# A change to a kernel

A Trainium2 kernel in raw Bass for eight cores. Each change is traced through the code before it is run; then its result is given, and at the end why.

## The inputs

From the reference program:

~~~python
kernel_name = 'mk_xattn_seq_d2_seqx_r8_94ce6d'
~~~

The reference program's inputs, by name, type and shape, before any split over the cores:

~~~text
x: float32 [4, 256, 256]
ctx_2048: float32 [4, 256, 256]
mask_BxS2_bf1: bool [4, 256]
L0_xattn_Wq: float32 [256, 256]
L0_xattn_Wk: float32 [256, 256]
L0_xattn_Wv: float32 [256, 256]
L0_xattn_Wo: float32 [256, 256]
L0_xattn_ln_gamma: float32 [256]
L0_xattn_ln_beta: float32 [256]
L0_xattn_gate: float32 [1]
L1_xattn_ln1_scale: float32 [256]
L1_xattn_ln1_offset: float32 [256]
L1_xattn_wq1: float32 [256, 2048]
L1_xattn_bq1: float32 [2048]
L1_xattn_wk1: float32 [256, 2048]
L1_xattn_bk1: float32 [2048]
L1_xattn_wv1: float32 [256, 2048]
L1_xattn_bv1: float32 [2048]
L1_xattn_wo1: float32 [2048, 256]
L1_xattn_bo1: float32 [256]
L1_xattn_bias_k1: float32 [1, 1, 16, 128]
L1_xattn_bias_v1: float32 [1, 1, 16, 128]
L1_xattn_ln2_scale: float32 [256]
L1_xattn_ln2_offset: float32 [256]
L1_xattn_wq2: float32 [256, 2048]
L1_xattn_bq2: float32 [2048]
L1_xattn_wk2: float32 [256, 2048]
L1_xattn_bk2: float32 [2048]
L1_xattn_wv2: float32 [256, 2048]
L1_xattn_bv2: float32 [2048]
L1_xattn_wo2: float32 [2048, 256]
L1_xattn_bo2: float32 [256]
L1_xattn_bias_k2: float32 [1, 1, 16, 128]
L1_xattn_bias_v2: float32 [1, 1, 16, 128]
L1_xattn_ln_mlp_scale: float32 [256]
L1_xattn_ln_mlp_offset: float32 [256]
L1_xattn_w_fc1: float32 [256, 1024]
L1_xattn_b_fc1: float32 [1024]
L1_xattn_w_fc2: float32 [1024, 256]
L1_xattn_b_fc2: float32 [256]
~~~

## The kernel

This version passes the check below. Parts that the changes do not touch are left out, as marked.

~~~python
from contextlib import ExitStack
import numpy as np
import concourse.bass as bass
from concourse import mybir
from concourse.alu_op_type import AluOpType as ALU
ACT = mybir.ActivationFunctionType
F32 = mybir.dt.float32
F32R = mybir.dt.float32r
U8 = mybir.dt.uint8
AX_X = mybir.AxisListType.X
P = 128
CORES = 8
BATCH, SEQ, HID = 4, 256, 256
QH = BATCH * SEQ // CORES // P
assert QH == 1
KT = HID // P
TT = SEQ // P
HEADS = 16
EPS = 1e-5
HD0 = HID // HEADS
SLOT0 = 32
HT0 = P // HD0
# ... lines 23 to 26 left out
LAYERS = 2
HD = 128
SCALE = float(HD) ** -0.5
QUAD = 4
QW = QUAD * HD
QUADS = LAYERS * HEADS // QUAD
LQ = HEADS // QUAD
PAIRS = LAYERS * HEADS // 2
LP = HEADS // 2
TOK = SEQ + 1
KW = SEQ + 2
FF = 1024
FT = FF // P
WARM_UP = 10
VSLOTS = 4
PT_SLOTS = 4
WSLOTS = 2
W2_AT, W2_PARTS = 10, 4
C_LN = 0
NORMS = 4
C_GATE = C_LN + NORMS * 2 * KT
C_B1 = C_GATE + 1
C_OWN = C_B1 + FT
C_BQ = C_OWN + G0_PAIR
C_BK = C_BQ + LAYERS * HEADS
C_BIASK = C_BK + LAYERS * HEADS
C_BIASV = C_BIASK + LAYERS * HEADS
C_END = C_BIASV + LAYERS * HEADS
G0 = HEADS // 2
V, K, Q, A = "V", "K", "Q", "A"
GATED_FILL = {1: [(V, 0, 0)], 2: [(V, 0, 1)], 3: [(K, 0)], 4: [(K, 1)], 5: [(V, 1, 0)], 6: [(V, 1, 1)], 7: [(K, 2)],
              8: [(K, 3)], 9: [(V, 2, 0)]}
END_FILL = [
# ... lines 60 to 63 left out
STEP_FILL = {
# ... lines 65 to 67 left out
BETA_AT = {2: -8, 3: -5, 4: 0, 5: 1, 6: 7, 7: 9}
GATED_AT = -(G0 + 3)
ACT_HI = {-12: [(V, 0, 0), (V, 0, 1)], -11: [(K, 0, 0)], -10: [(K, 0, 1)], -9: [(V, 1, 0)], -8: [(V, 1, 1)],
# ... lines 71 to 75 left out
POOL_LO = {-12: [(V, 0, 1)], -11: [(K, 0, 0)], -10: [(K, 0, 1)], -9: [(V, 1, 0)],
# ... lines 77 to 95 left out
RING = projection_order()
RING_AT = {item: i for i, item in enumerate(RING)}
RING_BANKS = 3
def build_program(nc, x_rows, x_t, ctx_rows, ctx_t, mask_rows, cols, ident_in, w0q, w0k, w0v, w0o,
                  wv, wk, wq, wo, bv_rows, out_rows, w1, w2, out):
    with ExitStack() as ctx:
        def sb(name, shape, dt=F32, on=ctx):
            return on.enter_context(nc.sbuf_tensor(name, shape, dt))
        def sem(name):
            return ctx.enter_context(nc.semaphore(name))
        sc = ctx.enter_context(nc.psum_tensor("sc", [P, 2, 512], F32))
        pt_ps = ctx.enter_context(nc.psum_tensor("pt_ps", [P, 512], F32))
        a_ps = ctx.enter_context(nc.psum_tensor("a_ps", [P, 512], F32))
        o_ps = ctx.enter_context(nc.psum_tensor("o_ps", [P, 512], F32))
        ring = [ctx.enter_context(nc.psum_tensor(f"ring{i}", [P, 512], F32)) for i in range(RING_BANKS)]
        def ring_bank(item):
            return ring[RING_AT[item] % RING_BANKS]
        prm = sb("prm", [P, C_END])
        ident = sb("ident", [P, P])
        x = sb("x", [P, HID])
        xb = sb("xb", [P, HID])
        xn = sb("xn", [P, HID])
        zero, eps = sb("zero", [P, P]), sb("eps", [P, 1])
        hT = sb("hT", [P, KT, P])
        rows_b = sb("rows_b", [P, LAYERS + 1, HID])
        ln_st, ln_mv = sb("ln_st", [P, TT, 6]), sb("ln_mv", [P, TT, 2])
        ln_sd, ln_rstd = sb("ln_sd", [P, TT]), sb("ln_rstd", [P, TT])
        ct_raw = sb("ct_raw", [P, KT, SEQ])
        ctxH, ctxL = sb("ctxH", [P, KT, SEQ], F32R), sb("ctxL", [P, KT, SEQ], F32R)
        unread = sb("unread", [P, 2 * NORMS])
        told = sb("told", [P, 2])
        nb, sm, rs = sb("nb", [P, 2, 2]), sb("sm", [P, 2, 2]), sb("rs", [P, 2, 2])
        pr = sb("pr", [P, 2, 2, KW])
        pt = sb("pt", [P, PT_SLOTS, 512])
        wv_raw, wk_raw, wq_raw = [sb(n, [P, 2, KT * QW]) for n in ("wv_raw", "wk_raw", "wq_raw")]
        wo_raw = sb("wo_raw", [P, QUAD * HID])
        wvH, wvL = sb("wvH", [P, WSLOTS, KT, QW], F32R), sb("wvL", [P, WSLOTS, KT, QW], F32R)
        wkH, wkL = sb("wkH", [P, WSLOTS, KT, QW], F32R), sb("wkL", [P, WSLOTS, KT, QW], F32R)
        woH, woL = sb("woH", [P, 2, QUAD, HID], F32R), sb("woL", [P, 2, QUAD, HID], F32R)
        bv_s, beta_s = sb("bv_s", [QUADS, 2, QW]), sb("beta_s", [QUADS, QW])
        beta = sb("beta", [P, 2, QW])
        beta_rows = nc.dram_tensor("beta_rows", (QUADS, QW), F32).ap()
        kb_d = sb("kb_d", [P, LAYERS * HEADS])
        kb_s = sb("kb_s", [P, LAYERS * HEADS])
        kbH, kbL = sb("kbH", [P, LAYERS * HEADS], F32R), sb("kbL", [P, LAYERS * HEADS], F32R)
        qH, qL = sb("qH", [P, 2, 2, P], F32R), sb("qL", [P, 2, 2, P], F32R)
        kH, kL = sb("kH", [P, VSLOTS, QUAD, KW], F32R), sb("kL", [P, VSLOTS, QUAD, KW], F32R)
        v = sb("v", [P, VSLOTS, TT, QW])
        a_last = sb("a_last", [P, 2, P])
# ... lines 145 to 160 left out
        w1_s = sb("w1_s", [P, KT, FF])
        w2_s, w2H, w2L = sb("w2_s", [P, FT, HID]), sb("w2H", [P, FT, HID], F32R), sb("w2L", [P, FT, HID], F32R)
        gel = wq_raw[:, 0].rearrange("p (f q) -> p f q", q=P)
        gelH, gelL = [t[:, 0].rearrange("p k (f q) -> p (k f) q", q=P) for t in (wvH, wvL)]
        res = sb("res", [P, HID])
        d_crows = [sem(f"d_crows{t}") for t in range(TT)]
        d_xt, d_w0q, d_prm, d_ident, d_w0k, d_w0v, d_w0o = [
            sem("d_" + n) for n in ("xt", "w0q", "prm", "ident", "w0k", "w0v", "w0o")]
        d_ct, d_mask, d_x, d_rows, d_w1, d_w2, d_out = [
            sem("d_" + n) for n in ("ct", "mask", "x", "rows", "w1", "w2", "out")]
        d_wv, d_wk, d_wq, d_beta = [[sem(f"d_{n}{i}") for i in range(2)] for n in ("wv", "wk", "wq", "beta")]
        d_bv, d_rows_out = sem("d_bv"), sem("d_rows_out")
        d_wo = [sem(f"d_wo{h}") for h in range(2)]
        c_hi, c_lo = sem("c_hi"), sem("c_lo")
        wv_hi, wv_lo, wk_hi, wk_lo = [
            [sem(f"{n}{i}") for i in range(WSLOTS)] for n in ("wv_hi", "wv_lo", "wk_hi", "wk_lo")]
        wo_hi, wo_lo = sem("wo_hi"), sem("wo_lo")
        beta_done, kb_diff, kb_scaled, kb_hi, kb_lo, kb_in = [
            sem(n) for n in ("beta_done", "kb_diff", "kb_scaled", "kb_hi", "kb_lo", "kb_in")]
        ln_stat, ln_agg, ln_dev, ln_rs, ln_xn, ln_tr, ln_aff = [
            sem(n) for n in ("ln_stat", "ln_agg", "ln_dev", "ln_rs", "ln_xn", "ln_tr", "ln_aff")]
        consts = sem("consts")
        q0_mm, q0m_hi, q0m_lo, k0_mm, k0_hi, k0_lo, v0_mm, v0_zero, v0_cp = [
            sem(n) for n in ("q0_mm", "q0m_hi", "q0m_lo", "k0_mm", "k0_hi", "k0_lo",
                             "v0_mm", "v0_zero", "v0_cp")]
        mask_s, mask_ready, gate_t, a0_cp, o0_mm = [
            sem(n) for n in ("mask_s", "mask_ready", "gate_t", "a0_cp", "o0_mm")]
        s_mm, s_max, s_exp, s_rs, s_norm, t_mm, pt_cp, pv_mm = [
            sem(n) for n in ("s_mm", "s_max", "s_exp", "s_rs", "s_norm", "t_mm", "pt_cp", "pv_mm")]
        a_hi, a_lo, o_mm, x_add, xb_add = [sem(n) for n in ("a_hi", "a_lo", "o_mm", "x_add", "xb_add")]
        q_mm, q_hi, q_lo, k_mm, k_hi, k_lo, v_mm, v_add = [
            sem(n) for n in ("q_mm", "q_hi", "q_lo", "k_mm", "k_hi", "k_lo", "v_mm", "v_add")]
        f1_mm, f1_gelu, w2_hi, w2_lo, gel_hi, gel_lo, f2_mm, f2_add = [
            sem(n) for n in ("f1_mm", "f1_gelu", "w2_hi", "w2_lo", "gel_hi", "gel_lo", "f2_mm", "f2_add")]
        as_f32 = lambda ap: ap.bitcast(F32)
        def w2_part(tile, i):
            f = FT // W2_PARTS
            return tile[:, i * f:(i + 1) * f, :]
        def context_bank(kt):
            return (ring_bank("LN0"), pt_ps)[kt]
        def gated_head(k, h):
            return k // 2 * HG0 + k % 2 + 2 * h
        def three_passes(pe, dst, lhs, rhs, first, last):
            pe.matmul(dst, lhs[0], rhs[0], start=first, stop=False)
            pe.matmul(dst, lhs[0], rhs[1], start=False, stop=False)
            return pe.matmul(dst, lhs[1], rhs[0], start=False, stop=last)
# ... lines 207 to 220 left out
        def split_count(n, halves):
            return n // WSLOTS * 2 + halves
        def heads_bank(p, h):
            hh = h if p == PAIRS - 1 else p % 2 * 2 + h
            return (ring_bank((A, p)) if p == PAIRS - 1 else a_ps)[:, hh * P:(hh + 1) * P]
        def half(ap, h):
            return ap[:, h * 512:(h + 1) * 512]
        def flat(ap):
            return ap.rearrange("p a b -> p (a b)")
        block = ctx.enter_context(nc.Block())
        @block.sync
        def _(sp):
            def load_wv(n):
                if n >= 2:
                    sp.wait_ge(wv_hi[(n - 2) % WSLOTS], split_count(n - 2, 2))
                    sp.wait_ge(wv_lo[(n - 2) % WSLOTS], split_count(n - 2, 2))
                sp.dma_start(wv_raw[:, n % 2, :], wv[n]).then_inc(d_wv[n % 2], 16)
            def load_wk(n):
                if n >= 2:
                    sp.wait_ge(wk_hi[(n - 2) % WSLOTS], split_count(n - 2, 2))
                    sp.wait_ge(wk_lo[(n - 2) % WSLOTS], split_count(n - 2, 2))
                sp.dma_start(wk_raw[:, n % 2, :], wk[n]).then_inc(d_wk[n % 2], 16)
            def load_beta(n):
                if n >= 2:
                    sp.wait_ge(v_add, TT * (n - 2) + TT)
                if n == 0:
                    sp.wait_ge(d_rows_out, 16)
                src = beta_rows[n]
                sp.dma_start(beta[:, n % 2, :], bass.AP(tensor=src.tensor, offset=src.offset,
                                                        ap=[[0, P], [1, QW]])).then_inc(d_beta[n % 2], 16)
            def load_wq(n):
                if n >= 2:
                    sp.wait_ge(q_mm, 2 * (n - 2) + 2)
                sp.dma_start(wq_raw[:, n % 2, :], wq[n]).then_inc(d_wq[n % 2], 16)
            def load_wo(n, h):
                if n >= 1:
                    sp.wait_ge(wo_hi, 2 * n + h - 1)
                    sp.wait_ge(wo_lo, 2 * n + h - 1)
                sp.dma_start(half(wo_raw, h), half(wo[n], h)).then_inc(d_wo[h], 16)
            def load_w1():
                sp.wait_ge(x_add, 1)
                sp.dma_start(flat(w1_s[:, :, :]), w1).then_inc(d_w1, 16)
            def load_w2():
                sp.wait_ge(x_add, 1)
                sp.dma_start(flat(w2_s[:, :, :]), w2).then_inc(d_w2, 16)
            for t in range(TT):
                sp.dma_start(c_rows[:, t, :], ctx_rows[:, t * HID:(t + 1) * HID]).then_inc(d_crows[t], 16)
            sp.dma_start(ident[:, :], ident_in).then_inc(d_ident, 16)
            sp.dma_start(flat(bv_s[:, :, :]), bv_rows).then_inc(d_bv, 16)
            sp.dma_start(prm[:, :], cols).then_inc(d_prm, 16)
            sp.dma_start(flat(xt_raw[:, :, :]), x_t).then_inc(d_xt, 16)
            sp.dma_start(flat(w0q_s[:, :, :]), w0q).then_inc(d_w0q, 16)
            sp.dma_start(flat(w0k_s[:, :, :]), w0k).then_inc(d_w0k, 16)
            sp.dma_start(mask8[:, :], mask_rows).then_inc(d_mask, 16)
            sp.dma_start(flat(w0v_s[:, :, :]), w0v).then_inc(d_w0v, 16)
            sp.dma_start(flat(ct_raw[:, :, :]), ctx_t).then_inc(d_ct, 16)
            sp.wait_ge(beta_done, 1)
            sp.dma_start(beta_rows, beta_s[:, :]).then_inc(d_rows_out, 16)
            load_wv(0)
            load_wk(0)
            load_wv(1)
            load_beta(0)
            load_wk(1)
            load_beta(1)
            sp.dma_start(flat(w0o_s[:, :, :]), w0o).then_inc(d_w0o, 16)
            sp.dma_start(x[:, :], x_rows).then_inc(d_x, 16)
            sp.dma_start(flat(rows_b[:, :, :]), bass.AP(tensor=out_rows.tensor, offset=out_rows.offset,
                                                        ap=[[0, P], [1, (LAYERS + 1) * HID]])).then_inc(d_rows, 16)
            done_at = {item[:2]: step for step in sorted(POOL_LO) for item in POOL_LO[step]}
            later = [(2 * (n - 1) + h, load_wo, n, h) for n in range(1, QUADS) for h in range(2)]
            for n in range(2, QUADS):
                later += [(done_at[V, n - 2], load_wv, n), (BETA_AT[n], load_beta, n),
                          (done_at[K, n - 2], load_wk, n), (2 * (n - 2) - 1, load_wq, n)]
            later += [(-8, load_wq, 0), (-6, load_wq, 1), (-5, load_wo, 0, 0), (-5, load_wo, 0, 1)]
            later += [(5, load_w2), (7, load_w1)]
            for step, load, *quad in sorted(later, key=lambda entry: entry[0]):
                load(*quad)
            sp.wait_ge(f2_add, 1)
            sp.dma_start(out, res[:, :]).then_inc(d_out, 16)
            sp.wait_ge(d_out, 16)
        @block.tensor
        def _(pe):
            def take_bank(item):
                i = RING_AT[item]
                if i >= RING_BANKS:
                    pe.wait_ge(*released(RING[i - RING_BANKS]))
                return ring_bank(item)
            def norm_transposes(i):
                pe.wait_ge(ln_xn, TT + i)
                for kt in range(KT):
                    mm = pe.transpose(pt_ps[:, kt * P:(kt + 1) * P], xn[:, kt * P:(kt + 1) * P], ident[:, :])
                mm.then_inc(ln_tr, 1)
            def project_v(n, tt):
                dst = take_bank((V, n, tt))
                pe.wait_ge(wv_lo[n % WSLOTS], split_count(n, 2))
                for kt in range(KT):
                    t = slice(tt * P, (tt + 1) * P)
                    w = n % WSLOTS
                    mm = three_passes(pe, dst[:, :], (ctxH[:, kt, t], ctxL[:, kt, t]),
                                      (wvH[:, w, kt, :], wvL[:, w, kt, :]), kt == 0, kt == KT - 1)
                mm.then_inc(v_mm, 1)
            def project_k(p):
                dst = take_bank((K, p))
                n = p // 2
                pe.wait_ge(wk_lo[n % WSLOTS], split_count(n, 2))
                for h in range(2):
                    for kt in range(KT):
                        c = (p % 2 * 2 + h) * HD
                        mm = three_passes(pe, dst[:, h * SEQ:(h + 1) * SEQ],
                                          (wkH[:, n % WSLOTS, kt, c:c + HD], wkL[:, n % WSLOTS, kt, c:c + HD]),
                                          (ctxH[:, kt, :], ctxL[:, kt, :]), kt == 0, kt == KT - 1)
                mm.then_inc(k_mm, 1)
            def project_q(p):
                dst = take_bank((Q, p))
                n = p // 2
                pe.wait_ge(d_wq[n % 2], 16 * (n // 2 + 1))
                pe.wait_ge(ln_aff, KT * (p // LP + 2))
                for h in range(2):
                    for kt in range(KT):
                        c = kt * QW + (p % 2 * 2 + h) * HD
                        mm = pe.matmul(dst[:, h * P:(h + 1) * P], wq_raw[:, n % 2, c:c + HD], hT[:, kt, :],
                                       start=kt == 0, stop=kt == KT - 1)
                mm.then_inc(q_mm, 1)
            def fill(items):
                for item in items:
                    if item[0] == V:
                        project_v(*item[1:])
                    else:
                        project_k(*item[1:])
            def keep_warm(products):
                for _ in range(products):
                    pe.matmul(sc[:, 0, 0:P], zero[:, :], zero[:, :], start=True, stop=True)
            pe.wait_ge(consts, 1)
            keep_warm(WARM_UP)
            pe.wait_ge(d_ident, 16)
            for tt in range(TT):
                pe.wait_ge(ln_xn, tt + 1)
                for kt in range(KT):
                    mm = pe.transpose(context_bank(kt)[:, tt * P:(tt + 1) * P], c_n[:, tt, kt * P:(kt + 1) * P],
                                      ident[:, :])
            mm.then_inc(ln_tr, 1)
            pe.wait_ge(d_xt, 16)
            pe.wait_ge(d_w0q, 16)
# ... lines 364 to 368 left out
            def gated_keys(t):
                if t == 0:
                    pe.wait_ge(d_w0k, 16)
                    pe.wait_ge(ln_aff, KT)
                else:
                    pe.wait_ge(k0_lo, t)
                for kt in range(KT):
                    mm = pe.matmul(ring_bank("K0")[:, t * SEQ:(t + 1) * SEQ], w0k_s[:, kt, t * P:(t + 1) * P],
                                   anT[:, kt, :], start=kt == 0, stop=kt == KT - 1)
                mm.then_inc(k0_mm, 1)
            def gated_rows():
                dst = a_ps
                pe.wait_ge(d_w0v, 16)
                for tt in range(TT):
                    for kt in range(KT):
                        mm = pe.matmul(dst[:, tt * HID:(tt + 1) * HID], anT[:, kt, tt * P:(tt + 1) * P],
                                       w0v_s[:, kt, :], start=kt == 0, stop=kt == KT - 1)
                mm.then_inc(v0_mm, 1)
            def transposes(s):
                pe.wait_ge(s_norm, s + 1)
                if s >= 1:
                    pe.wait_ge(pt_cp, s)
                for h in range(2):
                    for tt in range(TT):
                        c = (h * TT + tt) * P
                        mm = pe.transpose(pt_ps[:, c:c + P], pr[:, s % 2, h, tt * P:(tt + 1) * P], ident[:, :])
                mm.then_inc(t_mm, 1)
# ... lines 396 to 423 left out
            def gated_output(g):
                if g == 0:
                    pe.wait_ge(d_w0o, 16)
                pe.wait_ge(a0_cp, g + 1)
                mm = pe.matmul(o_ps[:, 0:HID], a0[:, g, :], w0o_s[:, g, :], start=g == 0, stop=g == NG0 - 1)
                if g == NG0 - 1:
                    mm.then_inc(o0_mm, 1)
# ... lines 431 to 462 left out
            def values(p):
                n = p // 2
                pe.wait_ge(pt_cp, G0 + p + 1)
                pe.wait_ge(v_add, TT * n + TT)
                if p == 0:
                    pe.wait_ge(a0_cp, NG0)
# ... lines 469 to 472 left out
                for h in range(2):
                    hh = p % 2 * 2 + h
                    for tt in range(TT):
                        mm = pe.matmul(heads_bank(p, h), v[:, n % VSLOTS, tt, hh * HD:(hh + 1) * HD],
                                       pt[:, (G0 + p) % PT_SLOTS, (h * TT + tt) * P:(h * TT + tt + 1) * P],
                                       start=tt == 0, stop=tt == TT - 1)
                mm.then_inc(pv_mm, 1)
            def output(p):
                n = p // 2
                if p == PAIRS - 1:
                    pe.wait_ge(a_hi, 2 * PAIRS)
                    pe.wait_ge(d_wo[1], 16 * QUADS)
                    for h in range(2):
                        mm = pe.matmul(o_ps[:, 0:HID], a_last[:, h, :], wo_raw[:, (2 + h) * HID:(3 + h) * HID],
                                       start=False, stop=h == 1)
                    mm.then_inc(o_mm, 1)
                    return
                pe.wait_ge(a_lo, 2 * p + 2)
                pe.wait_ge(wo_lo, 2 * n + 1 + p % 2)
                if p % LP == 0:
                    pe.wait_ge(x_add, p // LP + 1)
                for h in range(2):
                    hh = p % 2 * 2 + h
                    mm = three_passes(pe, o_ps[:, 0:HID], (aH[:, p % 2, h, :], aL[:, p % 2, h, :]),
                                      (woH[:, n % 2, hh, :], woL[:, n % 2, hh, :]),
                                      p % LP == 0 and h == 0, p % LP == LP - 1 and h == 1)
                mm.then_inc(o_mm, 1)
# ... lines 500 to 532 left out
            output(p - 3)
            pe.wait_ge(xb_add, LAYERS)
            pe.matmul(o_ps[:, 0:HID], ident[:, :], xb[:, :], start=False, stop=False)
            transposes(G0 + p)
            values(p - 1)
            output(p - 2)
            values(p)
            output(p - 1)
            output(p)
            keep_warm(9)
            norm_transposes(NORMS - 1)
            keep_warm(4)
            pe.wait_ge(d_w1, 16)
            for i in range(FT // 2):
                dst = take_bank(("F", i))
                for j in range(2):
                    f = 2 * i + j
                    for kt in range(KT):
                        if f == 0:
                            pe.wait_ge(ln_aff, KT * (NORMS - 1) + kt + 1)
                        mm = pe.matmul(dst[:, j * P:(j + 1) * P], w1_s[:, kt, f * P:(f + 1) * P], hT[:, kt, :],
                                       start=kt == 0, stop=kt == KT - 1)
                mm.then_inc(f1_mm, 1)
            pe.wait_ge(w2_lo, W2_PARTS)
            pe.wait_ge(xb_add, LAYERS + 1)
            for f in range(FT):
                pe.wait_ge(gel_lo, f // 2 + 1)
                mm = three_passes(pe, o_ps[:, 0:HID], (gelH[:, f, :], gelL[:, f, :]), (w2H[:, f, :], w2L[:, f, :]),
                                  f == 0, f == FT - 1)
            mm.then_inc(f2_mm, 1)
        @block.scalar
        def _(act):
            def norm_affine(i, kt, dst, src):
                act.wait_ge(ln_tr, i + 1)
                c = C_LN + i * 2 * KT + kt
                act.activation(dst, src, ACT.Identity, bias=prm[:, c + KT:c + KT + 1],
                               scale=prm[:, c:c + 1]).then_inc(ln_aff, 1)
            def gated_keys_hi(t):
                act.wait_ge(k0_mm, t + 1)
                act.activation(k0H[:, t, :], ring_bank("K0")[:, t * SEQ:(t + 1) * SEQ], ACT.Copy).then_inc(k0_hi, 1)
            def load_table(func, i):
                act.activation(unread[:, i:i + 1], eps[:, :], func)
            def norm_deviation(i):
                tiles = TT if i == 0 else 1
                act.wait_ge(ln_agg, TT + i)
                act.activation(ln_sd[:, 0:tiles], ln_mv[:, 0:tiles, 1], ACT.Sqrt,
                               bias=eps[:, :]).then_inc(ln_dev, 1)
            def splits_hi(step):
                for kind, n, h in ACT_HI.get(step, []):
                    raw, hi, loaded, done, used = {
                        V: (wv_raw, wvH, d_wv, wv_hi, v_mm), K: (wk_raw, wkH, d_wk, wk_hi, k_mm)}[kind]
                    act.wait_ge(loaded[n % 2], 16 * (n // 2 + 1))
                    if n >= WSLOTS:
                        act.wait_ge(used, 2 * (n - WSLOTS) + 2)
                    act.activation(half(flat(hi[:, n % WSLOTS]), h), half(raw[:, n % 2, :], h),
                                   ACT.Copy).then_inc(done[n % WSLOTS], 1)
            def exponentials(s, src, scale, width):
                act.wait_ge(s_max, s + 1)
                if s >= 2:
                    act.wait_ge(t_mm, s - 1)
                    act.wait_ge(s_rs, s - 1)
                for h in range(2):
                    e = act.activation(pr[:, s % 2, h, 0:width], src[:, h, 0:width], ACT.Exp,
                                       bias=nb[:, s % 2, h:h + 1], scale=scale, accum_out=sm[:, s % 2, h:h + 1])
                e.then_inc(s_exp, 1)
            def copy_transposed(s):
                act.wait_ge(t_mm, s + 1)
                if s >= PT_SLOTS:
                    act.wait_ge(pv_mm, s - PT_SLOTS + 1)
                act.activation(pt[:, s % PT_SLOTS, :], pt_ps[:, :], ACT.Copy).then_inc(pt_cp, 1)
            def key_hi(p):
                act.wait_ge(k_mm, p + 1)
                n = p // 2
                if n >= VSLOTS:
                    act.wait_ge(s_mm, G0 + 2 * (n - VSLOTS) + 2)
                act.activation(kH[:, n % VSLOTS, p % 2 * 2:p % 2 * 2 + 2, 0:SEQ],
                               ring_bank((K, p))[:, :].rearrange("p (h t) -> p h t", h=2),
                               ACT.Copy, scale=SCALE).then_inc(k_hi, 1)
            def query_hi(p):
                act.wait_ge(q_mm, p + 1)
                if p >= 2:
                    act.wait_ge(s_mm, G0 + p - 1)
                for h in range(2):
                    c = C_BQ + 2 * p + h
                    act.activation(qH[:, p % 2, h, :], ring_bank((Q, p))[:, h * P:(h + 1) * P], ACT.Identity,
                                   bias=prm[:, c:c + 1]).then_inc(q_hi, 1)
            def values_hi(p):
                act.wait_ge(pv_mm, G0 + p + 1)
                if p >= 2:
                    act.wait_ge(o_mm, p - 1)
                for h in range(2):
                    c = C_BIASV + 2 * p + h
                    dst = aH[:, p % 2, h, :] if p < PAIRS - 1 else a_last[:, h, :]
                    act.activation(dst, heads_bank(p, h), ACT.Identity, bias=prm[:, c:c + 1]).then_inc(a_hi, 1)
            def fill_hi(items):
                for item in items:
                    if item[0] == K:
                        key_hi(item[1])
            act.wait_ge(consts, 2)
            load_table(ACT.Sqrt, 0)
            norm_deviation(0)
            load_table(ACT.Exp, 1)
            act.wait_ge(d_prm, 16)
            act.activation(prm[:, C_GATE:C_GATE + 1], prm[:, C_GATE:C_GATE + 1], ACT.Tanh).then_inc(gate_t, 1)
            act.wait_ge(kb_scaled, 1)
            act.activation(kbH[:, :], kb_s[:, :], ACT.Copy).then_inc(kb_hi, 1)
# ... lines 639 to 644 left out
            for k in range(G0 + 3):
                if k >= 4 and k % 2 == 0:
                    g = (k - 4) // 2
                    act.wait_ge(pv_mm, k - 2)
                    act.activation(a0[:, g, :], a_ps[:, g * P:(g + 1) * P], ACT.Copy).then_inc(a0_cp, 1)
                if 2 <= k < G0 + 2:
                    copy_transposed(k - 2)
# ... lines 652 to 685 left out
            exponentials(G0 + p - 1, sc, 1.0, TOK)
            values_hi(p - 2)
            copy_transposed(G0 + p - 1)
            exponentials(G0 + p, sc, 1.0, TOK)
            copy_transposed(G0 + p)
            values_hi(p - 1)
            values_hi(p)
            load_table(ACT.Sqrt, 2 * NORMS - 2)
            norm_deviation(NORMS - 1)
            load_table(ACT.Gelu, 2 * NORMS - 1)
            for f in range(FT):
                act.wait_ge(f1_mm, f // 2 + 1)
                act.activation(gel[:, f, :], ring_bank(("F", f // 2))[:, f % 2 * P:(f % 2 + 1) * P], ACT.Gelu,
                               bias=prm[:, C_B1 + f:C_B1 + f + 1]).then_inc(f1_gelu, 1)
        @block.vector
        def _(dve):
            def norm(i, srcs, dsts, done):
                for t, src in enumerate(srcs):
                    if i == 0:
                        dve.wait_ge(d_crows[t], 16)
                    dve.bn_stats(ln_st[:, t, :], src).then_inc(ln_stat, 1)
                dve.wait_ge(ln_stat, done + len(srcs))
                for t in range(len(srcs)):
                    dve.bn_aggr(ln_mv[:, t, :], ln_st[:, t, :]).then_inc(ln_agg, 1)
                t = len(srcs)
                dve.wait_ge(ln_dev, i + 1)
                dve.reciprocal(ln_rstd[:, 0:t], ln_sd[:, 0:t]).then_inc(ln_rs, 1)
                dve.wait_ge(ln_rs, i + 1)
                for t, (src, dst) in enumerate(zip(srcs, dsts)):
                    dve.tensor_scalar(dst, src, ln_mv[:, t, 0:1], ln_rstd[:, t:t + 1],
                                      ALU.subtract, ALU.mult).then_inc(ln_xn, 1)
            def maxima(p):
                s = G0 + p
                dve.wait_ge(s_mm, s + 1)
                dve.wait_ge(s_exp, s - 1)
                dve.tensor_reduce(nb[:, s % 2, :], sc[:, :, 0:TOK], AX_X, ALU.max, negate=True).then_inc(s_max, 1)
            def normalise(s):
                dve.wait_ge(s_exp, s + 1)
                dve.reciprocal(rs[:, s % 2, :], sm[:, s % 2, :]).then_inc(s_rs, 1)
                dve.wait_ge(s_rs, s + 1)
                for h in range(2):
                    t = dve.tensor_scalar(pr[:, s % 2, h, 0:SEQ], pr[:, s % 2, h, 0:SEQ],
                                          rs[:, s % 2, h:h + 1], None, ALU.mult, ALU.add, accum_out=told[:, h:h + 1])
                t.then_inc(s_norm, 1)
            def value_add(n, tt):
                dve.wait_ge(v_mm, TT * n + tt + 1)
                dve.wait_ge(d_beta[n % 2], 16 * (n // 2 + 1))
                if n >= VSLOTS:
                    dve.wait_ge(pv_mm, G0 + 2 * (n - VSLOTS) + 2)
                dve.tensor_tensor(v[:, n % VSLOTS, tt, :], ring_bank((V, n, tt))[:, :], beta[:, n % 2, :],
                                  ALU.add).then_inc(v_add, 1)
            def key_lo(p):
                n = p // 2
                dve.wait_ge(k_hi, p + 1)
                hh = p % 2 * 2
                dve.scalar_tensor_tensor(kL[:, n % VSLOTS, hh:hh + 2, 0:SEQ],
                                         ring_bank((K, p))[:, :].rearrange("p (h t) -> p h t", h=2), SCALE,
                                         as_f32(kH[:, n % VSLOTS, hh:hh + 2, 0:SEQ]),
                                         ALU.mult, ALU.subtract).then_inc(k_lo, 1)
            def query_lo(p):
                dve.wait_ge(q_hi, 2 * p + 2)
                for h in range(2):
                    c = C_BQ + 2 * p + h
                    dve.scalar_tensor_tensor(qL[:, p % 2, h, :], ring_bank((Q, p))[:, h * P:(h + 1) * P],
                                             prm[:, c:c + 1], as_f32(qH[:, p % 2, h, :]),
                                             ALU.add, ALU.subtract).then_inc(q_lo, 1)
            def values_lo(p):
                dve.wait_ge(a_hi, 2 * p + 2)
                for h in range(2):
                    c, hh = C_BIASV + 2 * p + h, p % 2 * 2 + h
                    dve.scalar_tensor_tensor(aL[:, p % 2, h, :], a_ps[:, hh * P:(hh + 1) * P], prm[:, c:c + 1],
                                             as_f32(aH[:, p % 2, h, :]), ALU.add, ALU.subtract).then_inc(a_lo, 1)
            def split_wo_hi(n, h):
                dve.wait_ge(d_wo[h], 16 * (n + 1))
                if n >= 2:
                    dve.wait_ge(o_mm, 2 * (n - 2) + 2)
                dve.tensor_copy(half(flat(woH[:, n % 2]), h), half(wo_raw[:, :], h)).then_inc(wo_hi, 1)
            def fill_lo(items):
                for item in items:
                    if item[0] == V:
                        value_add(*item[1:])
                    else:
                        key_lo(item[1])
            def mask_queries():
                src = ring_bank("Q0")[:, 0:KT * P]
                for i in range(G0_PAIR):
                    dve.tensor_scalar(q0mH[:, i, :], src, prm[:, C_OWN + i:C_OWN + i + 1], None,
                                      ALU.mult).then_inc(q0m_hi, 1)
                for i in range(G0_PAIR):
                    dve.wait_ge(q0m_hi, i + 1)
                    dve.scalar_tensor_tensor(q0mL[:, i, :], src, prm[:, C_OWN + i:C_OWN + i + 1],
                                             as_f32(q0mH[:, i, :]), ALU.mult, ALU.subtract).then_inc(q0m_lo, 1)
            def gated_keys_lo(t):
                dve.wait_ge(k0_hi, t + 1)
                dve.tensor_tensor(k0L[:, t, :], ring_bank("K0")[:, t * SEQ:(t + 1) * SEQ], as_f32(k0H[:, t, :]),
                                  ALU.subtract).then_inc(k0_lo, 1)
            def gated_values_copy():
                dve.wait_ge(v0_zero, 1)
                dve.wait_ge(v0_mm, 1)
                dve.tensor_copy(v0p[:, :, :, 0:HD0].rearrange("p t h d -> p (t h) d"),
                                a_ps[:, :].rearrange("p (n d) -> p n d", d=HD0)).then_inc(v0_cp, 1)
            def gated_maxima(k):
                dve.wait_ge(s_mm, k + 1)
                if k >= 2:
                    dve.wait_ge(s_exp, k - 1)
                for h in range(2):
                    t = dve.tensor_tensor_reduce(
                        out=s0[:, k % 2, h, :], in0=sc[:, h, 0:SEQ], in1=maskb[:, :],
                        scale=-1.0, scalar=3.0e38, op0=ALU.add, op1=ALU.min, accum_out=nb[:, k % 2, h:h + 1])
                t.then_inc(s_max, 1)
            dve.memset(zero[:, :], 0.0).then_inc(consts, 1)
            dve.memset(eps[:, :], EPS).then_inc(consts, 1)
            norm(0, [c_rows[:, t, :] for t in range(TT)], [c_n[:, t, :] for t in range(TT)], 0)
            dve.wait_ge(d_prm, 16)
            dve.wait_ge(ln_tr, 1)
            dve.tensor_scalar(anT[:, 1, :], context_bank(1)[:, 0:SEQ], prm[:, C_LN + 1:C_LN + 2],
                              prm[:, C_LN + KT + 1:C_LN + KT + 2], ALU.mult, ALU.add).then_inc(ln_aff, 1)
            dve.wait_ge(q0_mm, 1)
            mask_queries()
# ... lines 805 to 807 left out
            dve.wait_ge(mask_s, 1)
            dve.tensor_scalar(maskb[:, :], maskb[:, :], 1.0, 3.0e38, ALU.subtract, ALU.mult).then_inc(mask_s, 1)
            dve.wait_ge(mask_s, 2)
            dve.tensor_scalar(maskb[:, :], maskb[:, :], 10.0, None, ALU.mult).then_inc(mask_ready, 1)
            dve.wait_ge(mask_ready, 1)
            gated_maxima(0)
            dve.wait_ge(wv_hi[0], 1)
            dve.tensor_tensor(half(flat(wvL[:, 0]), 0), half(wv_raw[:, 0, :], 0), as_f32(half(flat(wvH[:, 0]), 0)),
                              ALU.subtract).then_inc(wv_lo[0], 1)
            gated_values_copy()
            for k in range(G0):
# ... lines 819 to 830 left out
            for l in range(LAYERS):
                first, last = l * LP, (l + 1) * LP - 1
                if l == 0:
                    dve.wait_ge(o0_mm, 1)
                    dve.scalar_tensor_tensor(x[:, :], o_ps[:, 0:HID], prm[:, C_GATE:C_GATE + 1], x[:, :],
                                             ALU.mult, ALU.add).then_inc(x_add, 1)
                else:
                    dve.wait_ge(o_mm, l * LP)
                    dve.wait_ge(xb_add, l)
                    dve.tensor_tensor(x[:, :], o_ps[:, 0:HID], xb[:, :], ALU.add).then_inc(x_add, 1)
                dve.wait_ge(x_add, l + 1)
                norm(l + 1, [x[:, :]], [xn[:, :]], TT + l)
# ... lines 843 to 869 left out
            split_wo_hi((p - 1) // 2, (p - 1) % 2)
            normalise(G0 + p - 1)
            maxima(p)
            fill_lo(STEP_FILL[p - 1])
            values_lo(p - 2)
            normalise(G0 + p)
            fill_lo(STEP_FILL[p])
            values_lo(p - 1)
            dve.wait_ge(o_mm, LAYERS * LP)
            norm(NORMS - 1, [o_ps[:, 0:HID]], [xn[:, :]], TT + LAYERS)
            dve.wait_ge(ln_tr, NORMS)
            c = C_LN + (NORMS - 1) * 2 * KT
            for kt in range(KT):
                dve.tensor_scalar(hT[:, kt, :], pt_ps[:, kt * P:(kt + 1) * P],
                                  prm[:, c + kt:c + kt + 1], prm[:, c + KT + kt:c + KT + kt + 1],
                                  ALU.mult, ALU.add).then_inc(ln_aff, 1)
            dve.tensor_tensor(xb[:, :], o_ps[:, 0:HID], rows_b[:, LAYERS, :], ALU.add).then_inc(xb_add, 1)
            for i in range(FT // 2):
                f = slice(2 * i, 2 * i + 2)
                dve.wait_ge(f1_gelu, 2 * i + 2)
                dve.tensor_copy(gelH[:, f, :], gel[:, f, :]).then_inc(gel_hi, 1)
                dve.wait_ge(gel_hi, i + 1)
                dve.tensor_tensor(gelL[:, f, :], gel[:, f, :], as_f32(gelH[:, f, :]), ALU.subtract).then_inc(gel_lo, 1)
            dve.wait_ge(xb_add, LAYERS + 1)
            dve.wait_ge(f2_mm, 1)
            dve.tensor_tensor(res[:, :], o_ps[:, 0:HID], xb[:, :], ALU.add).then_inc(f2_add, 1)
        @block.gpsimd
        def _(pool):
            def key_bias(n):
                if n >= VSLOTS:
                    pool.wait_ge(s_mm, G0 + 2 * (n - VSLOTS) + 2)
                for dst, src in ((kH, kbH), (kL, kbL)):
                    t = pool.tensor_scalar(dst[:, n % VSLOTS, :, SEQ:KW],
                                           as_f32(src[:, n * QUAD:(n + 1) * QUAD]).unsqueeze(2).to_broadcast(
                                               [P, QUAD, KW - SEQ]), 1.0, 1.0, ALU.mult, ALU.mult)
                t.then_inc(kb_in, 1)
            def splits_lo(step):
                for kind, n, h in POOL_LO.get(step, []):
                    raw, hi, lo, ready, done = {
                        V: (wv_raw, wvH, wvL, wv_hi, wv_lo), K: (wk_raw, wkH, wkL, wk_hi, wk_lo)}[kind]
                    pool.wait_ge(ready[n % WSLOTS], split_count(n, h + 1))
                    pool.tensor_tensor(half(flat(lo[:, n % WSLOTS]), h), half(raw[:, n % 2, :], h),
                                       as_f32(half(flat(hi[:, n % WSLOTS]), h)),
                                       ALU.subtract).then_inc(done[n % WSLOTS], 1)
            def split_wo_lo(n, h):
                pool.wait_ge(wo_hi, 2 * n + h + 1)
                if n >= 2:
                    pool.wait_ge(o_mm, 2 * (n - 2) + 2)
                pool.tensor_tensor(half(flat(woL[:, n % 2]), h), half(wo_raw[:, :], h),
                                   as_f32(half(flat(woH[:, n % 2]), h)), ALU.subtract).then_inc(wo_lo, 1)
            pool.memset(v0p[:, :, :, :], 0.0).then_inc(v0_zero, 1)
            pool.wait_ge(d_bv, 16)
            pool.tensor_tensor(beta_s[:, :], bv_s[:, 0, :], bv_s[:, 1, :], ALU.subtract).then_inc(beta_done, 1)
            pool.wait_ge(d_prm, 16)
            pool.tensor_tensor(kb_d[:, :], prm[:, C_BIASK:C_BIASK + LAYERS * HEADS],
                               prm[:, C_BK:C_BK + LAYERS * HEADS], ALU.subtract).then_inc(kb_diff, 1)
            pool.wait_ge(kb_diff, 1)
            pool.tensor_scalar(kb_s[:, :], kb_d[:, :], SCALE, 1.0, ALU.mult, ALU.mult).then_inc(kb_scaled, 1)
            pool.wait_ge(kb_hi, 1)
            pool.tensor_tensor(kbL[:, :], kb_s[:, :], as_f32(kbH[:, :]), ALU.subtract).then_inc(kb_lo, 1)
            pool.wait_ge(c_hi, KT)
            pool.tensor_tensor(ctxL[:, :, :], ct_raw[:, :, :], as_f32(ctxH[:, :, :]), ALU.subtract).then_inc(c_lo, 1)
            splits_lo(GATED_AT - 1)
            for k in range(-GATED_AT):
                splits_lo(GATED_AT + k)
                if k == 2:
                    pool.wait_ge(kb_lo, 1)
                    for n in range(VSLOTS):
                        key_bias(n)
            pool.wait_ge(d_rows, 16)
            for l in range(LAYERS):
                for p in range(l * LP, (l + 1) * LP):
                    if p < PAIRS - 1:
                        split_wo_lo(p // 2, p % 2)
                    if p % LP == 0:
                        pool.wait_ge(x_add, l + 1)
                        pool.tensor_tensor(xb[:, :], x[:, :], rows_b[:, l, :], ALU.add).then_inc(xb_add, 1)
                    splits_lo(p)
                    if W2_AT <= p < W2_AT + W2_PARTS:
                        i = p - W2_AT
                        pool.wait_ge(w2_hi, i + 1)
                        pool.tensor_tensor(w2_part(w2L, i), w2_part(w2_s, i), as_f32(w2_part(w2H, i)),
                                           ALU.subtract).then_inc(w2_lo, 1)
                    if p % 2 == 1 and VSLOTS <= p // 2 + VSLOTS < QUADS:
                        key_bias(p // 2 + VSLOTS)
def _by_partition(a):
    n = a.shape[0] // P
    return a.reshape(n, P, a.shape[1]).transpose(1, 0, 2).reshape(P, -1)
# ... lines 958 to 975 left out
    def quads(name):
        w = np.stack(layer(name)).reshape(LAYERS, KT, P, LQ, QW)
        return w.transpose(0, 3, 2, 1, 4).reshape(QUADS, P, KT * QW)
    wo = np.stack(layer("wo")).reshape(LAYERS, LQ, QUAD, HD, HID).transpose(0, 1, 3, 2, 4).reshape(QUADS, P, -1)
# ... lines 980 to 998 left out
def kernel(**inputs):
    import concourse.bacc as bacc
    from concourse.bass_utils import run_bass_kernel_spmd
    nc = bacc.Bacc("TRN2", target_bir_lowering=False, num_devices=CORES)
    maps = _layout(inputs)
    args = {name: nc.dram_tensor(name, a.shape, mybir.dt.from_np(a.dtype), kind="ExternalInput").ap()
            for name, a in maps[0].items()}
    out = nc.dram_tensor("out", (P, HID), F32, kind="ExternalOutput").ap()
    build_program(nc, **args, out=out)
    r = run_bass_kernel_spmd(nc, maps, core_ids=list(range(CORES)))
    return np.stack([r.results[c]["out"] for c in range(CORES)]).reshape(BATCH, SEQ, HID)
~~~

## The check

Each version is built for the chip and then run in the instruction-level simulator with its race detector on. The run must end, and the outputs must be finite and agree with the reference within bounds. A version can fail by a data race, a semaphore race, a deadlock, NaN or inf, wrong values, a read of memory that it has not written, or a refusal by the build. The simulator fills memory that was never written with NaN and refuses most reads of bytes that still belong to an earlier tile.

## Change 1, to the kernel above

~~~diff
--- before.py
+++ after.py
@@ -128,7 +128,7 @@
         pr = sb("pr", [P, 2, 2, KW])
         pt = sb("pt", [P, PT_SLOTS, 512])
         wv_raw, wk_raw, wq_raw = [sb(n, [P, 2, KT * QW]) for n in ("wv_raw", "wk_raw", "wq_raw")]
-        wo_raw = sb("wo_raw", [P, QUAD * HID])
+        wo_raw = sb("wo_raw", [P, 2, QUAD * HID])
         wvH, wvL = sb("wvH", [P, WSLOTS, KT, QW], F32R), sb("wvL", [P, WSLOTS, KT, QW], F32R)
         wkH, wkL = sb("wkH", [P, WSLOTS, KT, QW], F32R), sb("wkL", [P, WSLOTS, KT, QW], F32R)
         woH, woL = sb("woH", [P, 2, QUAD, HID], F32R), sb("woL", [P, 2, QUAD, HID], F32R)
@@ -170,7 +170,7 @@
             sem("d_" + n) for n in ("ct", "mask", "x", "rows", "w1", "w2", "out")]
         d_wv, d_wk, d_wq, d_beta = [[sem(f"d_{n}{i}") for i in range(2)] for n in ("wv", "wk", "wq", "beta")]
         d_bv, d_rows_out = sem("d_bv"), sem("d_rows_out")
-        d_wo = [sem(f"d_wo{h}") for h in range(2)]
+        d_wo = [[sem(f"d_wo{i}{h}") for h in range(2)] for i in range(2)]
         c_hi, c_lo = sem("c_hi"), sem("c_lo")
         wv_hi, wv_lo, wk_hi, wk_lo = [
             [sem(f"{n}{i}") for i in range(WSLOTS)] for n in ("wv_hi", "wv_lo", "wk_hi", "wk_lo")]
@@ -179,7 +179,7 @@
             sem(n) for n in ("beta_done", "kb_diff", "kb_scaled", "kb_hi", "kb_lo", "kb_in")]
         ln_stat, ln_agg, ln_dev, ln_rs, ln_xn, ln_tr, ln_aff = [
             sem(n) for n in ("ln_stat", "ln_agg", "ln_dev", "ln_rs", "ln_xn", "ln_tr", "ln_aff")]
-        consts = sem("consts")
+        consts, last_aff = sem("consts"), sem("last_aff")
         q0_mm, q0m_hi, q0m_lo, k0_mm, k0_hi, k0_lo, v0_mm, v0_zero, v0_cp = [
             sem(n) for n in ("q0_mm", "q0m_hi", "q0m_lo", "k0_mm", "k0_hi", "k0_lo",
                              "v0_mm", "v0_zero", "v0_cp")]
@@ -253,10 +253,10 @@
                     sp.wait_ge(q_mm, 2 * (n - 2) + 2)
                 sp.dma_start(wq_raw[:, n % 2, :], wq[n]).then_inc(d_wq[n % 2], 16)
             def load_wo(n, h):
-                if n >= 1:
-                    sp.wait_ge(wo_hi, 2 * n + h - 1)
-                    sp.wait_ge(wo_lo, 2 * n + h - 1)
-                sp.dma_start(half(wo_raw, h), half(wo[n], h)).then_inc(d_wo[h], 16)
+                if n >= 2:
+                    sp.wait_ge(wo_hi, 2 * (n - 2) + h + 1)
+                    sp.wait_ge(wo_lo, 2 * (n - 2) + h + 1)
+                sp.dma_start(half(wo_raw[:, n % 2], h), half(wo[n], h)).then_inc(d_wo[n % 2][h], 16)
             def load_w1():
                 sp.wait_ge(x_add, 1)
                 sp.dma_start(flat(w1_s[:, :, :]), w1).then_inc(d_w1, 16)
@@ -287,7 +287,7 @@
             sp.dma_start(flat(rows_b[:, :, :]), bass.AP(tensor=out_rows.tensor, offset=out_rows.offset,
                                                         ap=[[0, P], [1, (LAYERS + 1) * HID]])).then_inc(d_rows, 16)
             done_at = {item[:2]: step for step in sorted(POOL_LO) for item in POOL_LO[step]}
-            later = [(2 * (n - 1) + h, load_wo, n, h) for n in range(1, QUADS) for h in range(2)]
+            later = [(max(2 * (n - 2) + h, n + h - 2), load_wo, n, h) for n in range(1, QUADS) for h in range(2)]
             for n in range(2, QUADS):
                 later += [(done_at[V, n - 2], load_wv, n), (BETA_AT[n], load_beta, n),
                           (done_at[K, n - 2], load_wk, n), (2 * (n - 2) - 1, load_wq, n)]
@@ -310,6 +310,10 @@
                 for kt in range(KT):
                     mm = pe.transpose(pt_ps[:, kt * P:(kt + 1) * P], xn[:, kt * P:(kt + 1) * P], ident[:, :])
                 mm.then_inc(ln_tr, 1)
+            def last_transposes():
+                for kt in range(KT):
+                    pe.wait_ge(ln_xn, TT + NORMS - 1 + kt)
+                    pe.transpose((pt_ps, a_ps)[kt][:, 0:P], xn[:, kt * P:(kt + 1) * P], ident[:, :]).then_inc(ln_tr, 1)
             def project_v(n, tt):
                 dst = take_bank((V, n, tt))
                 pe.wait_ge(wv_lo[n % WSLOTS], split_count(n, 2))
@@ -481,9 +485,9 @@
                 n = p // 2
                 if p == PAIRS - 1:
                     pe.wait_ge(a_hi, 2 * PAIRS)
-                    pe.wait_ge(d_wo[1], 16 * QUADS)
+                    pe.wait_ge(d_wo[n % 2][1], 16 * (n // 2 + 1))
                     for h in range(2):
-                        mm = pe.matmul(o_ps[:, 0:HID], a_last[:, h, :], wo_raw[:, (2 + h) * HID:(3 + h) * HID],
+                        mm = pe.matmul(o_ps[:, 0:HID], a_last[:, h, :], wo_raw[:, n % 2, (2 + h) * HID:(3 + h) * HID],
                                        start=False, stop=h == 1)
                     mm.then_inc(o_mm, 1)
                     return
@@ -540,19 +544,23 @@
             output(p - 1)
             output(p)
             keep_warm(9)
-            norm_transposes(NORMS - 1)
-            keep_warm(4)
+            last_transposes()
+            keep_warm(2)
             pe.wait_ge(d_w1, 16)
-            for i in range(FT // 2):
-                dst = take_bank(("F", i))
-                for j in range(2):
-                    f = 2 * i + j
-                    for kt in range(KT):
-                        if f == 0:
-                            pe.wait_ge(ln_aff, KT * (NORMS - 1) + kt + 1)
-                        mm = pe.matmul(dst[:, j * P:(j + 1) * P], w1_s[:, kt, f * P:(f + 1) * P], hT[:, kt, :],
-                                       start=kt == 0, stop=kt == KT - 1)
-                mm.then_inc(f1_mm, 1)
+            first_two = [(0, 0), (2, 0), (0, 1), (2, 1)]
+            for f, kt in first_two + [(f, kt) for f in (1, 3, 4, 5, 6, 7) for kt in range(KT)]:
+                i, j = f // 2, f % 2
+                if j == 0 and kt == 0:
+                    take_bank(("F", i))
+                if f == 0:
+                    if kt == 0:
+                        pe.wait_ge(ln_aff, KT * (NORMS - 1) + 1)
+                    else:
+                        pe.wait_ge(last_aff, 1)
+                mm = pe.matmul(ring_bank(("F", i))[:, j * P:(j + 1) * P], w1_s[:, kt, f * P:(f + 1) * P], hT[:, kt, :],
+                               start=kt == 0, stop=kt == KT - 1)
+                if j == 1 and kt == KT - 1:
+                    mm.then_inc(f1_mm, 1)
             pe.wait_ge(w2_lo, W2_PARTS)
             pe.wait_ge(xb_add, LAYERS + 1)
             for f in range(FT):
@@ -692,6 +700,7 @@
             values_hi(p)
             load_table(ACT.Sqrt, 2 * NORMS - 2)
             norm_deviation(NORMS - 1)
+            norm_affine(NORMS - 1, 0, hT[:, 0, :], pt_ps[:, 0:P])
             load_table(ACT.Gelu, 2 * NORMS - 1)
             for f in range(FT):
                 act.wait_ge(f1_mm, f // 2 + 1)
@@ -699,7 +708,7 @@
                                bias=prm[:, C_B1 + f:C_B1 + f + 1]).then_inc(f1_gelu, 1)
         @block.vector
         def _(dve):
-            def norm(i, srcs, dsts, done):
+            def norm(i, srcs, dsts, done, parts=1):
                 for t, src in enumerate(srcs):
                     if i == 0:
                         dve.wait_ge(d_crows[t], 16)
@@ -711,9 +720,11 @@
                 dve.wait_ge(ln_dev, i + 1)
                 dve.reciprocal(ln_rstd[:, 0:t], ln_sd[:, 0:t]).then_inc(ln_rs, 1)
                 dve.wait_ge(ln_rs, i + 1)
+                w = HID // parts
                 for t, (src, dst) in enumerate(zip(srcs, dsts)):
-                    dve.tensor_scalar(dst, src, ln_mv[:, t, 0:1], ln_rstd[:, t:t + 1],
-                                      ALU.subtract, ALU.mult).then_inc(ln_xn, 1)
+                    for c in range(parts):
+                        dve.tensor_scalar(dst[:, c * w:(c + 1) * w], src[:, c * w:(c + 1) * w], ln_mv[:, t, 0:1],
+                                          ln_rstd[:, t:t + 1], ALU.subtract, ALU.mult).then_inc(ln_xn, 1)
             def maxima(p):
                 s = G0 + p
                 dve.wait_ge(s_mm, s + 1)
@@ -756,10 +767,10 @@
                     dve.scalar_tensor_tensor(aL[:, p % 2, h, :], a_ps[:, hh * P:(hh + 1) * P], prm[:, c:c + 1],
                                              as_f32(aH[:, p % 2, h, :]), ALU.add, ALU.subtract).then_inc(a_lo, 1)
             def split_wo_hi(n, h):
-                dve.wait_ge(d_wo[h], 16 * (n + 1))
+                dve.wait_ge(d_wo[n % 2][h], 16 * (n // 2 + 1))
                 if n >= 2:
                     dve.wait_ge(o_mm, 2 * (n - 2) + 2)
-                dve.tensor_copy(half(flat(woH[:, n % 2]), h), half(wo_raw[:, :], h)).then_inc(wo_hi, 1)
+                dve.tensor_copy(half(flat(woH[:, n % 2]), h), half(wo_raw[:, n % 2], h)).then_inc(wo_hi, 1)
             def fill_lo(items):
                 for item in items:
                     if item[0] == V:
@@ -876,13 +887,11 @@
             fill_lo(STEP_FILL[p])
             values_lo(p - 1)
             dve.wait_ge(o_mm, LAYERS * LP)
-            norm(NORMS - 1, [o_ps[:, 0:HID]], [xn[:, :]], TT + LAYERS)
-            dve.wait_ge(ln_tr, NORMS)
-            c = C_LN + (NORMS - 1) * 2 * KT
-            for kt in range(KT):
-                dve.tensor_scalar(hT[:, kt, :], pt_ps[:, kt * P:(kt + 1) * P],
-                                  prm[:, c + kt:c + kt + 1], prm[:, c + KT + kt:c + KT + kt + 1],
-                                  ALU.mult, ALU.add).then_inc(ln_aff, 1)
+            norm(NORMS - 1, [o_ps[:, 0:HID]], [xn[:, :]], TT + LAYERS, KT)
+            dve.wait_ge(ln_tr, NORMS + 1)
+            c = C_LN + (NORMS - 1) * 2 * KT + 1
+            dve.tensor_scalar(hT[:, 1, :], a_ps[:, 0:P], prm[:, c:c + 1], prm[:, c + KT:c + KT + 1],
+                              ALU.mult, ALU.add).then_inc(last_aff, 1)
             dve.tensor_tensor(xb[:, :], o_ps[:, 0:HID], rows_b[:, LAYERS, :], ALU.add).then_inc(xb_add, 1)
             for i in range(FT // 2):
                 f = slice(2 * i, 2 * i + 2)
@@ -915,7 +924,7 @@
                 pool.wait_ge(wo_hi, 2 * n + h + 1)
                 if n >= 2:
                     pool.wait_ge(o_mm, 2 * (n - 2) + 2)
-                pool.tensor_tensor(half(flat(woL[:, n % 2]), h), half(wo_raw[:, :], h),
+                pool.tensor_tensor(half(flat(woL[:, n % 2]), h), half(wo_raw[:, n % 2], h),
                                    as_f32(half(flat(woH[:, n % 2]), h)), ALU.subtract).then_inc(wo_lo, 1)
             pool.memset(v0p[:, :, :, :], 0.0).then_inc(v0_zero, 1)
             pool.wait_ge(d_bv, 16)
~~~

### Trace

1. The hunks in order:
- `wo_raw` goes from [P, 1024] to [P, 2, 1024].
- `d_wo` becomes `d_wo[slot][half]`; `last_aff` is new.
- `load_wo` waits on quad n-2 and targets slot n % 2; its step in `later` is new.
- New `last_transposes`: kt 0 into `pt_ps`, kt 1 into `a_ps`, one `ln_tr` increment each.
- The last `output` reads slot 1.
- The PE tail has a new feed-forward order over the ring banks.
- ACT gets `norm_affine(3, 0, ...)`.
- `norm` gets `parts`.
- `split_wo_hi` and `split_wo_lo` index the slot.
- The DVE tail splits the last norm in two and writes only `hT[:, 1, :]`, with `last_aff`.

2. Space. `wo_raw` grows by 4096 B per partition. The printed buffers come to about 208,400 B after the change, under about 212,800 B. Lines 145 to 160 hold further buffers, and the `on=` argument of `sb` allows reused regions, so no exact total can be formed. PSUM stays at 2+1+1+1+3 = 8 banks. Three semaphores are added to roughly 100, against the 256 on the core, of which some are reserved.

3. `load_wo` counts. Is a slot overwritten early? `wo_hi` and `wo_lo` rise once per half, in the order 2n+h.
- n=0 and n=1: no wait, first use of slots 0 and 1.
- n=2, h=0: waits for 1, which is half (0,0), the previous holder of those bytes.
- n=4, h=1: waits for 2*2+1+1 = 6, half (2,1).
- n=7, h=1: waits for 12, half (5,1).

Both the DVE reader and the Pool reader are waited for before each refill.

4. Can completions of two DMAs mix on one `d_wo`? Each semaphore serves one slot and half. Quad n is issued only after quad n-2 was split, and that split waited for the full count through `dve.wait_ge(d_wo[n % 2][h], 16 * (n // 2 + 1))`. For n=1 the value is 16, for n=6 it is 64. Quads 0 and 1 are in flight together on different semaphores, so no count can be met by the wrong transfer.

5. The last quad: `pe.wait_ge(d_wo[n % 2][1], 16 * (n // 2 + 1))` with n=7 is `d_wo[1][1]` at 64. Loads 1, 3, 5, 7 of half 1 give exactly 64. The operand `wo_raw[:, 1, 512:768]`, then 768:1024, lies in half 1. The half (7,1) is not split: Pool stops at p=14, and the printed DVE tail ends with (7,0).

6. Could the new SP order deadlock? Steps by `max(2*(n-2)+h, n+h-2)`: n=1 gives -1 and 0, n=2 gives 0 and 1, n=3 gives 2 and 3, n=7 gives 10 and 11. At step s the wait is for count s+1. Before the change, step s held `2n+h-1` with 2(n-1)+h = s, also s+1. So each remaining wait has the same value at the same step, and entries keep their place ahead of the others in a tie. The new loads at -1 and 0 for n=1 carry no wait. No SP wait is tightened, and every load comes no later than before.

7. `norm` with parts=1: `dst[:, 0:256]` is the whole row, one increment per tile. `ln_xn` reaches 2, 3, 4 after norms 0, 1, 2. With parts=KT, w=128, the last norm adds 5 and 6. `last_transposes` waits for `TT + NORMS - 1 + kt`, that is 5 and 6. The second DVE write covers xn columns 128:256 while PE reads 0:128, which are disjoint. DVE reads `o_ps` meanwhile and PE writes other banks. Old readers of `xn` were earlier PE transposes; DVE waited for `o_mm` 16 from later PE matmuls, which complete in program order.

8. Is `a_ps` free for the kt=1 transpose? Pair 15 is in the ring, so pair 14 is its last user. `output(14)` waits for `a_lo` 30, so `values_lo(14)` has read it. `output(15)` waits for `a_hi` 32, covering ACT's reads. Both precede `last_transposes` on PE. For `pt_ps`, `values(15)` waits for `pt_cp` 24, which closes ACT's final copy.

9. `ln_tr` values: context 1, norms 1 and 2 give 2 and 3, then 4 and 5. ACT waits for `i + 1` = 4 and reads `pt_ps`; PE's next write goes to `a_ps`, another bank. DVE waits for `NORMS + 1` = 5 and reads `a_ps`. The two readers never share a bank. `keep_warm(2)` writes only `sc`; the earlier `keep_warm(9)` is unchanged.

10. Parameters. `norm_affine(3, 0)`: c=12, scale column 12, bias column 14. DVE: c=13, multiply by 13, add 15. The old loop used 12/14 and 13/15. Multiply-add is `Identity` on ACT, SBUF pointers and a PSUM source are legal, and ACT already waited for `d_prm`. The Trainium skill's ScalarE page says cheap functions such as identity are filler in every table set, so placement between Sqrt and Gelu is fine.

11. Does PE read `hT` too soon? `ln_aff` stands at 6 after three norms, by the counts project_q uses (4 and 6). Only ACT's tail instruction adds the seventh, and PE waits for 7. `last_aff` has one increment, waited for before (0, 1). Products (2, 0) and (2, 1) follow those waits on the same queue. Older readers of `hT` on PE precede the transposes that both writers wait for.

12. Interleaved accumulation: does the start of f=2 wipe f=0? F0 and F1 are consecutive ring items if the unseen order keeps them so, hence in different banks; `first_mm` clears only its own bank. Order: f0k0, f2k0, f0k1, f2k1, f1, f3. f=1 clears F0's bits after f=0 is complete, and bits are not data; f=3 likewise. `projection_order` and `released` are left out.

13. Could `take_bank` for F1 hang, now placed before F0 finishes? It waits for an item three back, before F0. F3 waits for F0's release before f=6; f=1 already raised `f1_mm`, so ACT can proceed. `f1_mm` rises at f=1, 3, 5, 7; ACT's wait `f // 2 + 1` for f=2 is 2, met after f=3, so no PE write to the bank remains.

14. Removed DVE wait `ln_tr` 4 is replaced by 5. The following `xb` add still comes after PE's last read of `xb`. PE's `o_ps` rewrite waits for `xb_add` 3, after all DVE reads of `o_ps`.

15. Weighing: the riskiest new access is the transpose into `a_ps`, closed by `pe.wait_ge(a_lo, 2 * p + 2)` for pair 14 and `a_hi` 32. The remaining doubt is SBUF space behind unseen lines. No printed line gives a fault; the forecast is a pass.

Verdict before the run: it passes the check (chance of passing: 87 in 100).

### Result

The version passed the check. It also gave the right result on a Trainium2 chip.

## Why change 1 passed

A near version failed with a semaphore race:

~~~text
SemaphoreRace: DVE (I-2094) waits for semaphore $126 d_wo0 >= 16, which can be met by SP (I-99) (incremented it to 16) and also by SP (I-104) (incremented it to 32): on hardware the wait may pass after either.
~~~

From that version to this one:

~~~diff
--- before.py
+++ after.py
@@ -171,5 +171,5 @@
         d_wv, d_wk, d_wq, d_beta = [[sem(f"d_{n}{i}") for i in range(2)] for n in ("wv", "wk", "wq", "beta")]
         d_bv, d_rows_out = sem("d_bv"), sem("d_rows_out")
-        d_wo = [sem(f"d_wo{h}") for h in range(2)]
+        d_wo = [[sem(f"d_wo{i}{h}") for h in range(2)] for i in range(2)]
         c_hi, c_lo = sem("c_hi"), sem("c_lo")
         wv_hi, wv_lo, wk_hi, wk_lo = [
@@ -257,5 +257,5 @@
                     sp.wait_ge(wo_hi, 2 * (n - 2) + h + 1)
                     sp.wait_ge(wo_lo, 2 * (n - 2) + h + 1)
-                sp.dma_start(half(wo_raw[:, n % 2], h), half(wo[n], h)).then_inc(d_wo[h], 16)
+                sp.dma_start(half(wo_raw[:, n % 2], h), half(wo[n], h)).then_inc(d_wo[n % 2][h], 16)
             def load_w1():
                 sp.wait_ge(x_add, 1)
@@ -314,6 +314,5 @@
                 for kt in range(KT):
                     pe.wait_ge(ln_xn, TT + NORMS - 1 + kt)
-                    pe.transpose(pt_ps[:, kt * P:(kt + 1) * P], xn[:, kt * P:(kt + 1) * P],
-                                 ident[:, :]).then_inc(ln_tr, 1)
+                    pe.transpose((pt_ps, a_ps)[kt][:, 0:P], xn[:, kt * P:(kt + 1) * P], ident[:, :]).then_inc(ln_tr, 1)
             def project_v(n, tt):
                 dst = take_bank((V, n, tt))
@@ -487,5 +486,5 @@
                 if p == PAIRS - 1:
                     pe.wait_ge(a_hi, 2 * PAIRS)
-                    pe.wait_ge(d_wo[1], 16 * QUADS)
+                    pe.wait_ge(d_wo[n % 2][1], 16 * (n // 2 + 1))
                     for h in range(2):
                         mm = pe.matmul(o_ps[:, 0:HID], a_last[:, h, :], wo_raw[:, n % 2, (2 + h) * HID:(3 + h) * HID],
@@ -769,5 +768,5 @@
                                              as_f32(aH[:, p % 2, h, :]), ALU.add, ALU.subtract).then_inc(a_lo, 1)
             def split_wo_hi(n, h):
-                dve.wait_ge(d_wo[h], 16 * (n + 1))
+                dve.wait_ge(d_wo[n % 2][h], 16 * (n // 2 + 1))
                 if n >= 2:
                     dve.wait_ge(o_mm, 2 * (n - 2) + 2)
@@ -892,5 +891,5 @@
             dve.wait_ge(ln_tr, NORMS + 1)
             c = C_LN + (NORMS - 1) * 2 * KT + 1
-            dve.tensor_scalar(hT[:, 1, :], pt_ps[:, P:2 * P], prm[:, c:c + 1], prm[:, c + KT:c + KT + 1],
+            dve.tensor_scalar(hT[:, 1, :], a_ps[:, 0:P], prm[:, c:c + 1], prm[:, c + KT:c + KT + 1],
                               ALU.mult, ALU.add).then_inc(last_aff, 1)
             dve.tensor_tensor(xb[:, :], o_ps[:, 0:HID], rows_b[:, LAYERS, :], ALU.add).then_inc(xb_add, 1)
~~~

Transfers for both slots of `wo_raw` can now be in flight at once. `load_wo(0, h)` and `load_wo(1, h)` carry no wait, since the guard is `if n >= 2`, and run at steps -5 and -1 or 0. What keeps their counts apart is `d_wo = [[sem(f"d_wo{i}{h}") for h in range(2)] for i in range(2)]`, with `.then_inc(d_wo[n % 2][h], 16)`. `load_wo(n, h)` for n >= 2 waits for the splits of quad n-2, and those splits had waited for its data. One semaphore therefore never has two transfers open.

The near version had one `d_wo[h]` for both slots. In its message, DVE's `d_wo0 >= 16` can be met by I-99 or by I-104. Only `load_wo(n, 0)` raises `d_wo0`, by 16 each time and in the order of n, so the increments to 16 and 32 are `load_wo(0, 0)` and `load_wo(1, 0)`. The wait is the `16 * (n + 1)` of `split_wo_hi(0, 0)`. The message names the fault, and the Trainium skill's DMA page gives the rule: one semaphore per in-flight slot, as a later transfer's engine increments can fill an earlier count. In the passing kernel before the change, the wait on `wo_hi` and `wo_lo` before every load with `n >= 1` protected this.

The near version also transposed the second half into `pt_ps` while ACT could read that bank. No run reports this. Here `(pt_ps, a_ps)[kt]` separates them.

The trace in hindsight. The forecast was right. Step 4 decided it: separate semaphores per slot and half, with quad n held behind the splits of quad n-2. Step 9 closed the second risk, PE and ACT in one bank. Recounted: waits of 1, 6 and 12 in step 3; 64 in step 5; `ln_xn` 5 and 6; `ln_tr` 4 and 5; `ln_aff` 7; about 208,400 B of printed buffers; roughly 100 semaphores. Step 2 rested on left-out buffers, and steps 12 and 13 on the left-out `projection_order` and `released`. The pass settles that the buffers fit, that the early `take_bank` does not hang, and that the interleaved products give right values, on the chip too.

To carry over. When a single DMA buffer becomes two slots and loads run ahead, check that each transfer which a wait on a completion semaphore does not count is ordered after that wait or after the transfers that the wait counts. When a reader is released halfway through a PSUM result, check that the rest is written to another bank or quadrant, or is ordered after that reader.
